# A change to a kernel

A Trainium2 kernel in raw Bass. Each change is traced through the code before it is run; then its result is given, and at the end why.

## The inputs

From the reference program:

~~~python
kernel_name = 'mk_xattn_ffn_d2_seqx_r8_ec6e37'
~~~

The reference program's inputs, by name, type and shape:

~~~text
x: float32 [4, 512, 128]
ctx_1024: float32 [4, 154, 128]
mask_BxS2_if0: int32 [4, 154]
L0_xattn_Wk: float32 [128, 128]
L0_xattn_bk: float32 [128]
L0_xattn_Wv: float32 [128, 128]
L0_xattn_bv: float32 [128]
L0_xattn_Wq: float32 [128, 128]
L0_xattn_bq: float32 [128]
L0_xattn_Woff: float32 [80, 128]
L0_xattn_boff: float32 [80]
L0_xattn_Wo: float32 [128, 128]
L0_xattn_bo: float32 [128]
L0_ffn_gate_w: float32 [32, 128]
L0_ffn_w1: float32 [32, 128, 96]
L0_ffn_w3: float32 [32, 128, 96]
L0_ffn_w2: float32 [32, 96, 128]
L0_ffn_e_bias: float32 [32]
L1_xattn_Wq: float32 [16, 128, 8]
L1_xattn_bq: float32 [16, 8]
L1_xattn_Wk: float32 [16, 128, 8]
L1_xattn_bk: float32 [16, 8]
L1_xattn_Wv: float32 [16, 128, 8]
L1_xattn_bv: float32 [16, 8]
L1_xattn_gamma: float32 [128]
L1_xattn_beta: float32 [128]
L1_ffn_gate_W: float32 [8, 128]
L1_ffn_W_gate: float32 [8, 512, 128]
L1_ffn_W_up: float32 [8, 512, 128]
L1_ffn_W_down: float32 [8, 128, 512]
~~~

## The kernel

This version passes the check below. Parts that the changes do not touch are left out, as marked.

~~~python
import math
from contextlib import ExitStack
import concourse.bass as bass
from concourse import mybir
F32 = mybir.dt.float32
F32R = mybir.dt.float32r
BF16 = mybir.dt.bfloat16
I32 = mybir.dt.int32
U32 = mybir.dt.uint32
ALU = mybir.AluOpType
ACT = mybir.ActivationFunctionType
AX_X = mybir.AxisListType.X
P = 128
B, S, D = 4, 512, 128
# ... lines 15 to 23 left out
E1, F1D = 8, 512
C0 = E0 * I0 // P
C1 = E1 * F1D // P
SINK = 20
EPS = 1e-5
EXP_FLOOR = -87.33654
NT = B * QT
class Steps:
    def __init__(self, eng, sem):
        self.eng, self.sem, self.n = eng, sem, 0
    def tick(self, ins):
        self.n += 1
        return ins.then_inc(self.sem, 1)
    def settle(self):
        if self.n:
            self.eng.wait_ge(self.sem, self.n)
    def link(self, ins):
        self.tick(ins)
        self.settle()
def seq_kernel(nc, a, out):
    ctx = ExitStack()
    with ctx:
        def sb(name, shape, dt=F32, where=ctx):
            return where.enter_context(nc.sbuf_tensor(name, shape, dt))
        def sem(name):
            return ctx.enter_context(nc.semaphore(name))
        PS = ctx.enter_context(nc.psum_tensor("PS", [P, 8, 512], F32))
        ident = sb("ident", [P, P])
# ... lines 52 to 87 left out
        xnT = sb("xnT", [D, S])
        pnT = sb("pnT", [D, S])
        xhi = sb("xhi", [D, S], F32R)
        xlo = sb("xlo", [D, S], F32R)
        cbT = sb("cbT", [3 * 32, S], BF16)
        with ExitStack() as vv_ctx:
            vv1 = sb("vv1", [P, NK, 2, QT * GH, HD], F32, vv_ctx)
        sg = sb("sg", [P, 2, S])
        hh = sb("hh", [P, 2, S])
        yT = sb("yT", [D, S])
# ... lines 98 to 116 left out
        mski = lsb("mski", [HK, M], I32)
# ... lines 118 to 129 left out
        qT = asb("qT", [D, S])
        v0 = asb("v0", [HK, S])
        v1 = asb("v1", [HK, S])
        vi = asb("vi", [HK, S], I32)
        dxf = asb("dxf", [HK, S])
        ibf = asb("ibf", [HK, S], BF16)
        cbc = asb("cbc", [P, GH, S], BF16)
        oh1 = asb("oh1", [P, 2, GH, S], BF16)
        oh2 = asb("oh2", [P, 2, S], BF16)
        gs = asb("gs", [P, 2, S])
# ... lines 140 to 157 left out
        qhi = csb("qhi", [P, 2, S], F32R)
        qtmp = csb("qtmp", [P, NG, S])
        qf = csb("qf", [P, NG, S], F32R)
        Ex2 = csb("Ex2", [P, S])
        ots = csb("ots", [P, S])
# ... lines 163 to 174 left out
        Ex = csb("Ex", [P, GH, S])
        rden = csb("rden", [P, QT, GH])
        c_ctx.close()
        loop_ctx.close()
        f_ctx = ExitStack()
        fsb = lambda name, shape, dt=F32: sb(name, shape, dt, f_ctx)
        wg1h = fsb("wg1h", [D, WSLOTS, F1D], F32R)
        wu1h = fsb("wu1h", [D, WSLOTS, F1D], F32R)
        with ExitStack() as raw_ctx:
            wg1r = sb("wg1r", [D, WSLOTS, F1D], F32, raw_ctx)
            wu1r = sb("wu1r", [D, WSLOTS, F1D], F32, raw_ctx)
        wg1l = fsb("wg1l", [D, WSLOTS, F1D], F32R)
# ... lines 187 to 193 stand in the diff
        sR = fsb("sR", [P, NT, E1])
        sE = fsb("sE", [P, NT, E1])
        sG = fsb("sG", [P, NT, E1])
# ... lines 197 to 203 stand in the diff
        rk2 = fsb("rk2", [P, NT, E1, E1])
        rank = fsb("rank", [P, NT, E1])
        f_ctx.close()
        consts_in = sem("consts_in")
        late_consts_in = sem("late_consts_in")
        experts0_in = sem("experts0_in")
        setup_pool = sem("setup_pool")
        consts_made = sem("consts_made")
        experts0_split = sem("experts0_split")
        experts0_low = sem("experts0_low")
        names = """next_in prev_in residual_made prev_used tails tailp tab_ps tab_f tab_split tab_ready ln_var ln_std xn_ready xnT_ps xnT_ready
# ... lines 215 to 221 stand in the diff
        s = {n: sem(n) for n in names}
        turn_sems = range(s[names[0]].num, s[names[-1]].num + 1)
        assert [s[n].num for n in names] == list(turn_sems)
        go = {e: sem("go_" + e) for e in ("pe", "act", "dve", "pool")}
        expert_in = [sem("expert%d_in" % e) for e in range(E1)]
        experts1_split = sem("experts1_split")
        x_split = sem("x_split")
        sk_dve = sem("sk_dve")
        sk_row_in = sem("sk_row_in")
        sk_row_exp = sem("sk_row_exp")
        sk_row_sum = sem("sk_row_sum")
        sk_row_ln = sem("sk_row_ln")
        sk_part_max = sem("sk_part_max")
        sk_turned = sem("sk_turned")
        sk_col_max = sem("sk_col_max")
        sk_col_spread = sem("sk_col_spread")
        sk_col_in = sem("sk_col_in")
# ... lines 239 to 246 stand in the diff
            eng.drain().then_inc(s["arrived"], 1)
            eng.wait_ge(go[name], 1)
            eng.sem_clear(go[name])
        @block.sync
        def _(sp):
            def load_batch(b):
                sp.dma_start(XI[:], a["x"][bass.ds(b, 1)].rearrange("a (t p) d -> p (a t) d", p=P)).then_inc(s["next_in"], 16)
                sp.dma_start(cpad[:], a["ctxp"][bass.ds(b, 1)].rearrange("a p m -> (a p) m")).then_inc(s["next_in"], 16)
                sp.dma_start(mski[:], a["mask"][bass.ds(b, 1)].rearrange("a p m -> (a p) m")).then_inc(s["next_in"], 16)
# ... lines 256 to 258 left out
            consts = [(ident[:], a["ident"]), (wq0[:], a["wq0"]), (bq0[:], a["bq0"]), (bcol[:], a["bcol"]),
                      (onerow[:], a["onerow"]), (woff[:], a["woff"]), (pcol[:], a["pcol"]), (locrow[:], a["locrow"]),
                      (wkv[:], a["wkv"]), (bkv[:], a["bkv"]), (vrow[:], a["vrow"]), (vtail[:], a["vtail"])]
            assert len(consts) == N_CONSTS
# ... lines 263 to 268 left out
            assert len(late) == N_LATE
# ... lines 270 to 274 left out
            def next_turn():
                sp.wait_ge(s["arrived"], 4)
                sp.sem_clear(turn_sems)
                for e in go:
                    sp.sem_inc(go[e], 1)
# ... lines 280 to 286 left out
            with sp.Fori(1, B - 1) as b:
# ... lines 288 to 294 left out
            load_previous(B - 1)
            sp.wait_ge(s["prev_in"], 16)
            next_turn()
            def load_expert(e):
                w = e % WSLOTS
                cols = slice(e * F1D, (e + 1) * F1D)
                sp.dma_start(wg1r[:, w, :], a["wg1"][:, cols]).then_inc(expert_in[e], 16)
                sp.dma_start(wu1r[:, w, :], a["wu1"][:, cols]).then_inc(expert_in[e], 16)
                sp.dma_start(wd1[:, w], a["wd1"][:, e * (F1D // P):(e + 1) * (F1D // P)]).then_inc(expert_in[e], 16)
            for e in range(WSLOTS):
                load_expert(e)
            next_turn()
            for e in range(WSLOTS, E1):
                sp.wait_ge(s["d_ps"], CHUNKS * B * (e - WSLOTS + 1))
                load_expert(e)
            for i, slot in enumerate(SLOTS):
                sp.wait_ge(s["x_sum"], i + 1)
                sp.dma_start(out[i:i + 1].rearrange("a (t p) d -> p (a t) d", p=P), XR[:, slot * QT:(slot + 1) * QT])\
                  .then_inc(s["out_in"], 16)
            sp.wait_ge(s["out_in"], 16 * B)
        @block.gpsimd
        def _(pool):
# ... lines 317 to 323 left out
            pool.tensor_copy(identb[:], ident[:]).then_inc(consts_made, 1)
            pool.wait_ge(setup_pool, 7)
            def prepare():
                c = Steps(pool, s["pool_step"])
                pool.wait_ge(s["next_in"], 48)
                for n in range(2):
                    src = cpad[:, P + n:P + n + 32].unsqueeze(1).to_broadcast([D, GH, 32])
                    pool.tensor_copy(ctail[:, n, :].rearrange("p (j r) -> p j r", j=GH), src).then_inc(s["tails"], 1)
                for i, ch in enumerate((1, 0)):
# ... lines 333 to 339 left out
            def tail_of_previous():
                pool.tensor_copy(ctailp[:].rearrange("p (j r) -> p j r", j=GH),
                                 cprev[:, P + 1:P + 33].unsqueeze(1).to_broadcast([D, GH, 32])).then_inc(s["tailp"], 1)
            def combine():
                c = Steps(pool, s["comb_step"])
                for g in range(NG - 1):
                    pool.wait_ge(s["coef_ready"], g + 1)
                    w = coef[:, g % 2].rearrange("p k s q -> p (k s q)").unsqueeze(2).to_broadcast([P, NK * 2 * QT * GH, HD])
                    v = vv[g % 2][:].rearrange("p k s q c -> p (k s q) c")
                    pool.tensor_tensor(v, v, w, ALU.mult).then_inc(s["vw_ready"], 1)
                    pool.wait_ge(s["vw_ready"], g + 1)
                    part = vv[g % 2][:].rearrange("p k s q c -> p (k s) (q c)")
                    for n in (5, 2, 1):
                        c.link(pool.tensor_tensor(part[:, 0:n], part[:, 0:n], part[:, n:2 * n], ALU.add))
                        if n == 5:
                            c.link(pool.tensor_tensor(part[:, 0:1], part[:, 0:1], part[:, 4:5], ALU.add))
                    pool.tensor_copy(ctok[:, :, g * GH * HD:(g + 1) * GH * HD],
                                     part[:, 0].rearrange("p (t c) -> p t c", t=QT)).then_inc(s["ctok_pool"], 1)
                    pool.wait_ge(s["ctok_pool"], g + 1)
            def split_queries():
                c = Steps(pool, s["split_step"])
                for g in range(NG):
                    pool.wait_ge(s["q1_ev"], g + 1)
                    c.link(pool.tensor_scalar(qhi[:, g % 2, :], qhi[:, g % 2, :].bitcast(F32), pcol[:, 3:4], None, ALU.mult))
                    pool.tensor_tensor(qf[:, g, :], qtmp[:, g, :], qhi[:, g % 2, :].bitcast(F32), ALU.add)\
                        .then_inc(s["qf_ready"], 1)
            def keep(slot):
                pool.tensor_tensor(XR[:, bass.ds(slot * QT, QT), :], XX[:, QT:],
                                   beta[:].unsqueeze(1).to_broadcast([P, QT, D]), ALU.add).then_inc(s["kept"], 1)
            def add_attention(slot, n):
                pool.wait_ge(s["att_normed"], n)
                pool.tensor_tensor(att[:], att[:], gamma[:].unsqueeze(1).to_broadcast([P, QT, D]), ALU.mult)\
                    .then_inc(s["gamma_step"], 1)
# ... lines 373 to 392 stand in the diff
                pool.wait_ge(x_split, 2 * i + 1)
                pool.tensor_tensor(xlall[:, rows], XT3[:, rows], xhall[:, rows].bitcast(F32), ALU.subtract).then_inc(x_split, 1)
            prepare()
            finish_turn(pool, "pool")
            pool.wait_ge(late_consts_in, 16 * N_LATE)
            pool.tensor_copy(ident3b[:], ident3[:]).then_inc(consts_made, 1)
            combine()
            prepare()
            finish_turn(pool, "pool")
# ... lines 402 to 410 left out
            with pool.Fori(1, B - 1) as b:
                turn_of_loop(b, True)
            turn_of_loop(B - 1, False)
            tail_of_previous()
            keep(0)
            add_attention(B - 1, 1)
            split_queries()
            split_expert(0)
            split_input(0)
            split_input(1)
            pool.wait_ge(s["xnT_ready"], 2)
            split_input(2)
            for e in range(1, WSLOTS):
                split_expert(e)
            pool.wait_ge(s["kept"], 1)
# ... lines 426 to 438 stand in the diff
                if j >= 2:
                    act.wait_ge(s["h_ready"], j - 1)
                act.activation(sg[:, j % 2, :], PS[:, 0, :], ACT.Silu).then_inc(s["sg_ready"], 1)
                between(j)
            act.wait_ge(s["acc_ps"], 1)
            act.copy(yT[:], PS[:, 3, :]).then_inc(s["yT_ready"], 1)
        @block.scalar
        def _(act):
            def deviation(n, tiles=slice(0, 2 * QT)):
                act.wait_ge(s["ln_var"], n)
                act.activation(std[:, tiles], var[:, tiles], ACT.Sqrt).then_inc(s["ln_std"], 1)
            def turned(n, dst, bank):
                act.wait_ge(s["xnT_ps"], n)
                act.copy(dst[:], PS[:, bank, :]).then_inc(s["xnT_ready"], 1)
            def sampling(prev, slot):
                for n in range(NG * NK + 1):
                    if prev and n in DEVIATIONS:
                        i = DEVIATIONS.index(n)
                        deviation(i + 1, slice(QT, 2 * QT) if i == 0 else slice(0, QT))
                    if n < NG * NK:
# ... lines 459 to 461 left out
                        act.copy(cbc[:, 0:2, :], PS[:, 0:2, :]).then_inc(s["ev_a"], 1)
# ... lines 463 to 465 left out
                        act.copy(cbc[:, 2:4, :], PS[:, 2:4, :]).then_inc(s["ev_b"], 1)
                    if n >= 1:
# ... lines 468 to 470 left out
                        act.copy(gs[:, (n - 1) % 2, :], PS[:, 5 + (n - 1) % 2, :]).then_inc(s["g_ev"], 1)
                    if n > NK and n % NK == 2:
                        g = n // NK - 1
                        act.wait_ge(s["sc_in"], g + 1)
                        act.activation(ee[:], sc[:], ACT.Exp, scale=0.5 * INV_SQRT).then_inc(s["sc_exp"], 1)
# ... lines 476 to 481 left out
                act.activation(ee[:], sc[:], ACT.Exp, scale=0.5 * INV_SQRT).then_inc(s["sc_exp"], 1)
# ... lines 483 to 486 left out
                act.mul(ctxT[:], PS[:, 0, :], 0.5).then_inc(s["ctxT_ready"], 1)
                if prev:
                    queries(range(2, NG))
            def finished(slot, n):
                act.wait_ge(s["xnT_ps"], n)
                act.copy(XT3[:, bass.ds(slot * S, S)], PS[:, 0, :])
                act.copy(yT[:], PS[:, 0, :]).then_inc(s["xnT_ready"], 1)
            def keys():
                for g in range(NG):
                    act.wait_ge(s["k1_ps"], 2 * (g // 2) + 2)
                    src = PS[:, K_BANK[g], (g % 2) * 256:(g % 2) * 256 + M]
                    act.activation(ktmp[:, g, :], src, ACT.Identity, bias=bqk1[:, 1, g:g + 1])
                    act.activation(khi[:, g, :], src, ACT.Identity, bias=bqk1[:, 1, g:g + 1]).then_inc(s["k1_ev"], 1)
            def values():
                act.wait_ge(s["v1_ps"], 1)
                act.copy(V1[:], PS[:, 5, :])
                for j in range(GH):
                    r = slice(32 * j, 32 * j + 32)
                    last = act.copy(V2d[r, :, r], PS[r, 6, :].rearrange("p (g j c) -> p g j c", g=NG, j=GH)[:, :, j, :])
                last.then_inc(s["v1_ready"], 1)
            def queries(groups):
                for g in groups:
# ... lines 509 to 511 left out
                    act.activation(qtmp[:, g, :], PS[:, 4 + g, :], ACT.Identity, bias=bqk1[:, 0, g:g + 1])
                    act.activation(qhi[:, g % 2, :], PS[:, 4 + g, :], ACT.Identity, bias=bqk1[:, 0, g:g + 1])\
                       .then_inc(s["q1_ev"], 1)
            def attend(j):
                g, part = (j - S_SLOT) // 3, (j - S_SLOT) % 3
                if j >= S_SLOT and g < NG and part == 0:
# ... lines 518 to 520 left out
                    act.activation(Ex[:, 2:4, :], PS[:, 6:8, :], ACT.Exp, scale=INV_SQRT).then_inc(s["e_b"], 1)
                    act.wait_ge(s["s_c"], g + 1)
                    act.activation(Ex2[:], PS[:, 5, :], ACT.Exp, scale=INV_SQRT).then_inc(s["e_c"], 1)
                if j >= S_SLOT and g < NG and part == 1:
                    act.wait_ge(s["s_a"], g + 1)
                    act.activation(Ex[:, 0:2, :], PS[:, 6:8, :], ACT.Exp, scale=INV_SQRT).then_inc(s["e_a"], 1)
            def prepare(j, ln, turns):
# ... lines 528 to 531 left out
                if j == Q_SLOT:
                    act.wait_ge(s["q_ps"], 1)
                    act.activation(qT[:], PS[:, 4, :], ACT.Identity, bias=bcol[:, 0:1]).then_inc(s["qT_ready"], 1)
            def batch(prev, more=True, slot=None):
                norms, turns = (4, 3) if prev else (1, 1)
                def between(j):
                    if j == 0:
                        act.wait_ge(s["cbT_ps"], 1)
                        act.copy(cbT[:], PS[0:96, 3, :].bitcast(BF16)[:, 0:S]).then_inc(s["cbT_ready"], 1)
# ... lines 541 to 547 left out
                act.copy(xhi[:], PS[:, 0, :]).then_inc(s["xhi_ready"], 1)
# ... lines 549 to 557 left out
            act.copy(wg0h[:], wg0r[:]).then_inc(experts0_split, 1)
            act.copy(wu0h[:], wu0r[:]).then_inc(experts0_split, 1)
# ... lines 560 to 562 left out
            with act.Fori(1, B - 1) as b:
                batch(True, slot=b - 1)
            batch(True, False, B - 2)
# ... lines 566 to 568 left out
            values()
            deviation(2, slice(0, QT))
            deviation(3, slice(0, QT))
            queries(range(NG))
            finished(B - 1, 2)
            for j in range(-1, S_SLOT + 3 * NG + 1):
                attend(j)
            deviation(4, slice(0, QT))
            deviation(5, slice(0, QT))
# ... lines 578 to 625 stand in the diff
                dve.wait_ge(s["sg_ready"], j + 1)
                dve.wait_ge(s["gu_ps"], j + 1)
                dve.tensor_tensor(sg[:, j % 2, :], sg[:, j % 2, :], PS[:, 1, :], ALU.mult).then_inc(s["h_used"], 1)
                dve.wait_ge(s["h_used"], j + 1)
                if j >= 2:
                    dve.wait_ge(s["d_ps"], j - 1)
                dve.tensor_tensor(hh[:, j % 2, :], sg[:, j % 2, :], PS[:, 2, :], ALU.mult).then_inc(s["h_ready"], 1)
                between(j)
        @block.vector
        def _(dve):
            dve.wait_ge(consts_in, 16 * N_CONSTS)
            dve.wait_ge(setup_pool, 7)
            def norm_stats(c, src, tiles):
# ... lines 639 to 645 left out
                dve.tensor_scalar(var[:, r], mv[:, r, 1], EPS, None, ALU.add).then_inc(s["ln_var"], 1)
            def norm_apply(c, src, dst, tiles, n):
                r = slice(tiles[0], tiles[-1] + 1)
                dve.wait_ge(s["ln_std"], n)
                c.link(dve.reciprocal(rstd[:, r], std[:, r]))
                for t in tiles:
                    last = dve.tensor_scalar(dst[:, t, :], src[:, t, :], mv[:, t, 0:1], rstd[:, t:t + 1],
                                             ALU.subtract, ALU.mult)
                return last
            def prepare(c, j, ln):
# ... lines 656 to 661 left out
                if j == TURN_SLOT:
                    c.link(dve.tensor_copy(mskf[:], mski[:]))
                    c.link(dve.reduce_sum(len3[:, 0:1], mskf[:], AX_X))
                    c.tick(dve.tensor_scalar(len3[:, 1:2], len3[:, 0:1], -1.0, float(M - 1), ALU.mult, ALU.add))
                    c.link(dve.tensor_scalar(len3[:, 2:3], len3[:, 0:1], float(M - 1), None, ALU.subtract))
                    c.link(dve.reciprocal(len3[:, 3:4], len3[:, 1:2]))
# ... lines 668 to 671 left out
                if j == OFF_SLOT:
                    dve.wait_ge(s["off_ps"], 1)
                    dve.tensor_scalar(v0[:], PS[0:HK, 4, :], bcol[0:HK, 1:2], pcol[0:HK, 2:3], ALU.add, ALU.add)\
                       .then_inc(s["off_read"], 1)
                    dve.wait_ge(s["off_read"], 1)
                    c.link(dve.tensor_tensor(v0[:], v0[:], locrow[:], ALU.add))
                if j == OFF_SLOT + 1:
                    c.link(dve.tensor_scalar(vi[:], v0[:], rlength, None, ALU.mult))
                    c.link(dve.scalar_tensor_tensor(out=v0[:], in0=vi[:], scalar=minus_length, in1=v0[:], op0=ALU.mult, op1=ALU.add))
                if j == OFF_SLOT + 2:
                    c.link(dve.tensor_scalar(v1[:], v0[:], rlength, 0.0, ALU.mult, ALU.is_lt))
                    c.link(dve.scalar_tensor_tensor(out=v0[:], in0=v1[:], scalar=length, in1=v0[:], op0=ALU.mult, op1=ALU.add))
                if j == OFF_SLOT + 3:
                    c.link(dve.tensor_scalar(v0[:], v0[:], float(M) / (M - 1), -0.5, ALU.mult, ALU.add))
# ... lines 686 to 689 left out
                if j == OFF_SLOT + 5:
                    c.tick(dve.tensor_scalar(ibf[:], v1[:], 1.0, None, ALU.add))
# ... lines 692 to 702 left out
                if j == DX_SLOT:
                    dve.wait_ge(s["tab_ready"], 1)
                    for h in range(GH):
                        r = slice(32 * h, 32 * h + 32)
                        for p in range(3):
                            c.tick(dve.tensor_copy(T2[r, p, :, r], T1[r, p, 1, :].rearrange("p (g h c) -> p g h c", g=NG, h=GH)[:, :, h, :]))
# ... lines 709 to 720 left out
            def costs(c, slot, n):
                dve.wait_ge(s["cost_out"], n)
                dve.tensor_scalar(CST[:, bass.ds(slot * QT, QT), :], PS[:, 1, 0:QT * E1].rearrange("p (t e) -> p t e", t=QT),
                                  -20.0, None, ALU.mult).then_inc(s["cost_read"], 1)
            def sampling(c, prev, slot):
# ... lines 726 to 735 left out
                def weights(g):
# ... lines 737 to 744 left out
                    dve.tensor_tensor(w[:, :, 1, :], w[:, :, 0, :], dxg[:, g], ALU.mult).then_inc(s["coef_ready"], 1)
# ... lines 746 to 797 left out
                else:
                    for n, (high, low, raw) in enumerate(((wg0h, wg0l, wg0r), (wu0h, wu0l, wu0r))):
                        dve.wait_ge(experts0_split, n + 1)
                        dve.tensor_tensor(low[:], raw[:], high[:].bitcast(F32), ALU.subtract).then_inc(experts0_low, 1)
# ... lines 802 to 804 left out
                dve.sem_inc(s["residual_made"], 1)
# ... lines 806 to 828 left out
            def split_keys(c):
                dve.wait_ge(s["k1_ev"], NG)
                for j in range(GH):
                    r = slice(32 * j, 32 * j + 32)
                    dve.scalar_tensor_tensor(out=Kbd[r, :, j, 0:M], in0=khi[r].bitcast(F32), scalar=pcol[r, 4:5],
                                             in1=ktmp[r], op0=ALU.mult, op1=ALU.add)
                    last = dve.scalar_tensor_tensor(out=Kb2[r, :, 32 * j:32 * j + M - P], in0=khi[r, :, P:M].bitcast(F32),
                                                    scalar=pcol[r, 4:5], in1=ktmp[r, :, P:M], op0=ALU.mult, op1=ALU.add)
                last.then_inc(s["kbd_ready"], 1)
            def attend(c, j):
                for n, (kind, g, t) in enumerate(MAX_UNITS):
                    if MX_SLOT + n // MX_PER != j:
                        continue
                    bank = 4 + 2 * (n % 2)
                    dve.wait_ge(s["mx_ps"], n + 1)
                    if kind == "turn":
                        dve.tensor_tensor(qf[:, g, :], qf[:, g, :].bitcast(F32), PS[:, bank, :], ALU.add).then_inc(s["mx_used"], 1)
                        continue
                    src = PS[:, bank:bank + 2, :].rearrange("p a (j m) -> p (a j) m", j=2)[:, :, 0:M]
                    dve.reduce_max(nmx[:, t, :], src, AX_X).then_inc(s["mx_used"], 1)
                    if t == QT - 1:
                        dve.wait_ge(s["mx_used"], n + 1)
                        nm = NMp[:, g % 2].rearrange("p t (j c) -> p t j c", j=GH)
                        c.link(dve.tensor_scalar(nmh[:], nmx[:], -1.0, None, ALU.mult))
                        dve.tensor_copy(nm[:, :, :, 24], nmh[:].bitcast(F32))
                        dve.scalar_tensor_tensor(out=nm[:, :, :, 25], in0=nmx[:], scalar=-1.0, in1=nmh[:].bitcast(F32),
                                                 op0=ALU.mult, op1=ALU.subtract).then_inc(s["nm_ready"], 1)
                        dve.wait_ge(s["nm_ready"], g + 1)
                g, part = (j - S_SLOT) // 3, (j - S_SLOT) % 3
                if j > S_SLOT and part == 0 and g <= NG:
# ... lines 859 to 861 left out
                    c.link(dve.reciprocal(rden[:], pt[:, :, :, HD]))
                    av = att[:, :, m * GH * HD:(m + 1) * GH * HD].rearrange("p t (j c) -> p t j c", j=GH)
                    for t in range(QT):
                        last = dve.tensor_tensor(av[:, t], pt[:, t, :, 0:HD],
                                                 rden[:, t, :].unsqueeze(2).to_broadcast([P, GH, HD]), ALU.mult)
                    last.then_inc(s["att_step"], 1)
                if j >= S_SLOT and part == 2 and g < NG:
# ... lines 869 to 872 left out
            def batch(b, prev, more=True):
# ... lines 874 to 889 left out
                dve.wait_ge(s["yt_ps"], 1)
                if prev:
                    dve.wait_ge(s["kept"], 1)
                c.link(dve.tensor_tensor(XX[:, QT:], XX[:, 0:QT], PS[:, 0, :].rearrange("p (t d) -> p t d", t=QT), ALU.add))
# ... lines 894 to 900 left out
            with dve.Fori(1, B - 1) as b:
                batch(b, True)
            batch(B - 1, True, False)
# ... lines 904 to 909 left out
            residual_stats(c, B - 1, 1)
            residual_normed(c, B - 1, 3)
            costs(c, B - 1, 1)
# ... lines 913 to 919 left out
            residual_normed(c, 0, 5)
            costs(c, 0, 2)
            finish_turn(dve, "dve")
            c = Steps(dve, sk_dve)
            dve.memset(onesm[:], 1.0).then_inc(sk_ones, 1)
            dve.wait_ge(sk_ones, 1)
            c.tick(dve.memset(scol[:, 2:4, :], 0.0))
            c.link(dve.tensor_copy(sT[:], CST[:]))
            m, rowsum, v, logsum = srow[:, 0, :], srow[:, 1, :], scol[:, 3, :], scol[:, 2, :]
# ... lines 929 to 936 stand in the diff
                c.link(dve.reduce_max(m, sR[:], AX_X))
                dve.tensor_tensor(sR[:], sR[:], over_experts(m), ALU.subtract).then_inc(sk_row_in, 1)
                dve.wait_ge(sk_row_in, it + 1)
                dve.reduce_max(scol[:, 0, :], sR[:].rearrange("p t e -> p e t"), AX_X).then_inc(sk_part_max, 1)
            def row_sums(it):
                dve.wait_ge(sk_turned, it + 1)
                dve.reduce_max(smx[:], PS[0:E1, 0, 0:P], AX_X).then_inc(sk_col_max, 1)
                dve.wait_ge(sk_row_exp, it + 1)
                c.link(dve.reduce_sum(rowsum, sE[:], AX_X))
                if it == SINK - 1:
                    dve.sem_inc(sk_row_sum, 1)
                c.tick(dve.reciprocal(srow[:, 3, :], rowsum))
            def columns_in(it):
                dve.wait_ge(sk_col_spread, it + 1)
                dve.tensor_tensor(sQ[:], sR[:], over_tokens(PS[:, 0, P:P + E1]), ALU.subtract).then_inc(sk_col_in, 1)
                c.link(dve.tensor_tensor(v, v, PS[:, 0, P:P + E1], ALU.add))
                c.tick(dve.tensor_tensor(sT[:], CST[:], over_tokens(v), ALU.subtract))
# ... lines 954 to 966 stand in the diff
                if n == 4:
                    dve.wait_ge(sk_row_exp, SINK + 1)
                    c.link(dve.tensor_tensor(sE[:], sE[:], rank[:], ALU.mult))
                if 5 <= n < 5 + NT // 2:
                    for t in range(2 * (n - 5), 2 * (n - 5) + 2):
                        mine = sE[:, t, :].unsqueeze(2).to_broadcast([P, E1, E1])
                        other = sE[:, t, :].unsqueeze(1).to_broadcast([P, E1, E1])
                        dve.tensor_tensor(rk1[:, t], other, mine, ALU.is_gt)
                        last = dve.tensor_tensor(rk2[:, t], other, mine, ALU.is_ge)
                    c.tick(last)
# ... lines 977 to 981 left out
                if n == 6 + NT // 2:
                    c.link(dve.tensor_tensor(r2, r2, lower[:].unsqueeze(1).to_broadcast([P, NT, E1 * E1]), ALU.mult))
                if n == 7 + NT // 2:
                    c.link(dve.tensor_tensor(r2, r2, r1, ALU.add))
                if n == 8 + NT // 2:
                    c.link(dve.reduce_sum(rank[:], rk2[:], AX_X))
                if n == 9 + NT // 2:
                    c.link(dve.tensor_scalar(sR[:], rank[:], 0.0, None, ALU.is_equal))
                    c.link(dve.tensor_scalar(rank[:], rank[:], 1.0, None, ALU.is_equal))
                    c.link(dve.tensor_tensor(sR[:], sR[:], sE[:, :, 0:1].to_broadcast([P, NT, E1]), ALU.mult))
                    c.link(dve.tensor_tensor(rank[:], rank[:], sE[:, :, 1:2].to_broadcast([P, NT, E1]), ALU.mult))
                    c.link(dve.tensor_tensor(sR[:], sR[:], rank[:], ALU.add))
            def add_result(r):
                e, slot = UNITS[RESULTS[r]]
                dve.wait_ge(s["yt_ps"], r + 1)
                if r:
                    dve.wait_ge(s["y_added"], r)
                for t in range(QT):
                    row = slot * QT + t
                    last = dve.scalar_tensor_tensor(out=XR[:, row, :], in0=PS[:, 0, t * P:(t + 1) * P],
                                                    scalar=sR[:, row, e:e + 1], in1=XR[:, row, :], op0=ALU.mult, op1=ALU.add)
                last.then_inc(s["y_added"], 1)
# ... lines 1004 to 1026 stand in the diff
                    transport(n)
                for r, when in enumerate(RESULTS_AT):
                    if when == n:
                        add_result(r)
            for r, when in enumerate(RESULTS_AT):
                if when == N_CHUNKS:
                    add_result(r)
        def pe_ffn(pe, chunks, wgh, wgl, wuh, wul, wd, turn_weights, between):
            def down(j):
                pe.wait_ge(s["h_ready"], j + 1)
                pe.matmul(PS[:, 3, :], wd[:, j, :], hh[:, j % 2, :], start=(j == 0), stop=(j == chunks - 1),
                          skip_group_check=True).then_inc(s["d_ps"], 1)
            for j in range(chunks):
                cs = slice(j * P, (j + 1) * P)
                if j >= 1:
                    pe.wait_ge(s["sg_ready"], j)
                for n, (w, x) in enumerate(((wgh, xhi), (wgh, xlo), (wgl, xhi))):
                    last = pe.matmul(PS[:, 0, :], w[:, cs], x[:], start=(n == 0), stop=(n == 2))
                last.then_inc(s["g_in"], 1)
                if j >= 1:
                    pe.wait_ge(s["h_used"], j)
                for n, (w, x) in enumerate(((wuh, xhi), (wuh, xlo), (wul, xhi))):
# ... lines 1049 to 1051 left out
                if j >= 1:
                    pe.wait_ge(s["h_ready"], j)
                for i in range(GH):
                    e = (GH * j + i) // (I0 // 32)
                    last = pe.matmul(PS[32 * i:32 * i + 32, 2, :], ident3b[:, e:e + 1].to_broadcast([96, 32]),
                                     cbT[:], start=True, stop=True)
                last.then_inc(s["gu_ps"], 1)
# ... lines 1059 to 1062 left out
            pe.wait_ge(s["d_ps"], chunks)
            pe.sem_inc(s["acc_ps"], 1)
            pe.wait_ge(s["yT_ready"], 1)
            for t in range(QT):
                last = pe.transpose(PS[:, 0, t * P:(t + 1) * P], yT[:, t * P:(t + 1) * P], ident[:])
            last.then_inc(s["yt_ps"], 1)
        @block.tensor
        def _(pe):
            pe.wait_ge(consts_in, 16 * N_CONSTS)
            pe.wait_ge(consts_made, 1)
            def turn(norms, t0, bank):
                pe.wait_ge(s["xn_ready"], norms)
                for t in range(QT):
                    last = pe.transpose(PS[:, bank, t * P:(t + 1) * P], xn[:, t0 + t, :], ident[:])
# ... lines 1077 to 1087 left out
            def prepare(j, norms, turns, prev):
# ... lines 1089 to 1107 left out
                for i, ch in enumerate((1, 0)):
                    if j == TABLE_SLOTS[i]:
# ... lines 1110 to 1112 left out
                        elif prev:
# ... lines 1114 to 1223 left out
            def attend(j):
                for n, (kind, g, t) in enumerate(MAX_UNITS):
# ... lines 1226 to 1233 left out
                    if kind == "turn":
                        pe.wait_ge(s["nm_ready"], g + 1)
                        for t in range(QT):
                            last = pe.transpose(PS[:, bank, t * P:(t + 1) * P], NMp[:, g % 2, t, :], ident[:])
# ... lines 1238 to 1244 left out
                g, part = (j - S_SLOT) // 3, (j - S_SLOT) % 3
                if j > S_SLOT and part == 0 and g <= NG:
                    m = g - 1
                    pe.wait_ge(s["ot_ev"], m + 1)
                    for t in range(QT):
                        last = pe.transpose(PS[:, 4, t * P:(t + 1) * P], ots[:, t * P:(t + 1) * P], ident[:])
                    last.then_inc(s["ott_ps"], 1)
                if j >= S_SLOT and g < NG and part == 0:
# ... lines 1253 to 1258 left out
                if j >= S_SLOT and g < NG and part == 1:
# ... lines 1260 to 1263 left out
                if j >= S_SLOT and g < NG and part == 2:
# ... lines 1265 to 1273 left out
            def batch(prev, more=True):
# ... lines 1275 to 1300 left out
                if prev:
                    pe.sem_inc(s["prev_used"], 1)
# ... lines 1303 to 1314 left out
            with pe.Fori(1, B - 1) as b:
# ... lines 1316 to 1329 left out
            def down(n):
                u, i = n // CHUNKS, n % CHUNKS
                pe.wait_ge(s["h_ready"], n + 1)
                if i == 0 and u >= 2:
                    pe.wait_ge(s["y_stored"], u - 1)
                pe.matmul(PS[:, 6 + u % 2, :], wd1[:, UNITS[u][0] % WSLOTS, i, :], hq[:, n % 4, :], start=(i == 0),
                          stop=(i == CHUNKS - 1), skip_group_check=True).then_inc(s["d_ps"], 1)
            def turn_result(r):
                pe.wait_ge(s["y_stored"], RESULTS[r] + 1)
# ... lines 1339 to 1345 stand in the diff
                e, slot = UNITS[u]
                cs, rows = slice(i * P, (i + 1) * P), slice(slot * S, (slot + 1) * S)
                if i == 0:
# ... lines 1349 to 1361 stand in the diff
                    last = pe.matmul(PS[:, 3 + n % 3, :], w[:, e % WSLOTS, cs], x[:, rows], start=(m == 0), stop=(m == 2))
# ... lines 1363 to 1382 stand in the diff
            for n in range(N_CHUNKS - LAG, N_CHUNKS):
                down(n)
            for r, when in enumerate(RESULTS_AT):
                if when == N_CHUNKS:
                    turn_result(r)
N_CONSTS, N_LATE = 12, 15
K_BANK = [3, 3, 2, 2]
MX_SLOT, MX_PER, S_SLOT = -1, 3, 6
NORM_SLOT, TURN_SLOT, Q_SLOT, QT_SLOT, OFF_SLOT, TABLE_SLOTS, DX_SLOT = 6, 8, 10, 11, 13, (14, 16), 19
DEVIATIONS = (1, 4, 11)
SLOTS = [1, 2, 3, 0]
# ... lines 1394 to 1404 stand in the diff
    _free = [u for u in _queue if CHUNKS * u + CHUNKS + LAG + 1 <= _n or _n == N_CHUNKS]
    for _u in _free if _n == N_CHUNKS else _free[:1]:
# ... lines 1407 to 1412 stand in the diff
    MAX_UNITS += [("max", _g, 0), ("max", _g, 1)]
    if _g >= 1:
        MAX_UNITS.append(("turn", _g - 1, 0))
    MAX_UNITS += [("max", _g, 2), ("max", _g, 3)]
MAX_UNITS.append(("turn", NG - 1, 0))
_OUTS = [((B, S, D), "float32")]
def _layout(x, ctx_1024, mask_BxS2_if0, **w):
    import numpy as np
    f = np.float32
# ... lines 1422 to 1427 left out
    a["ident"] = np.eye(P, dtype=f)
# ... lines 1429 to 1437 left out
    a["locrow"] = np.tile(np.arange(S, dtype=f), (HK, 1))
    a["erow"] = np.tile(np.arange(32, dtype=f), (P, 1))
    a["lower"] = np.tile(np.tril(np.ones((E1, E1), f), -1).reshape(1, -1), (P, 1))
# ... lines 1441 to 1475 left out
    cp = np.zeros((B, D, CW), f)
# ... lines 1477 to 1493 left out
~~~

## The check

Each version is built for the chip and then run in the instruction-level simulator with its race detector on. The run must end, and the outputs must be finite and agree with the reference within bounds. A version can fail by a data race, a semaphore race, a deadlock, NaN or inf, wrong values, a read of memory that it has not written, or a refusal by the build. The simulator fills memory that was never written with NaN and refuses most reads of bytes that still belong to an earlier tile.

## Change 1, to the kernel above

~~~diff
--- before.py
+++ after.py
@@ -187,7 +187,6 @@
         wu1l = fsb("wu1l", [D, WSLOTS, F1D], F32R)
         wd1 = fsb("wd1", [P, WSLOTS, F1D // P, D])
         xhall = fsb("xhall", [D, B * S], F32R)
-        er = fsb("er", [P, 3, S])
         gS = fsb("gS", [P, 3, S])
         hq = fsb("hq", [P, 4, S])
         yS = fsb("yS", [D, N_STORED + 4, S])
@@ -197,7 +196,7 @@
         sQ = fsb("sQ", [P, NT, E1])
         sT = fsb("sT", [P, NT, E1])
         srow = fsb("srow", [P, 4, NT])
-        scol = fsb("scol", [P, 4, E1])
+        scol = fsb("scol", [P, 6, E1])
         smx = fsb("smx", [E1, 1])
         onesm = fsb("onesm", [P, P])
         rk1 = fsb("rk1", [P, NT, E1, E1])
@@ -215,7 +214,7 @@
             q_ps qT_ready qhg_ready off_ps off_read off_ready dxT_ps dxg_ready
             bc_a bc_b bc_c ev_a ev_b oh_a oh_b oh_c g_ps g_ev pt_ps pt_used sc_in sc_exp coef_ready vw_ready ctok_pool ctok_ready
             ctxT_ps ctxT_ready y_ps xhi_ready xlo_ready lg_ps score_in cb3_ready cbT_ps cbT_ready
-            gu_ps g_in sg_ready h_used h_ready d_ps g_read e_ready r_ready p_ready up_ps y_stored y_added acc_ps yT_ready yt_ps x_sum
+            gu_ps g_in sg_ready h_used h_ready d_ps g_read up_ps y_stored y_added acc_ps yT_ready yt_ps x_sum
             q1_ps q1_ev k1_ps k1_ev v1_ps v1_ready kbd_ready qf_ready mx_ps mx_used nm_ready qn_ready cost_out x3_ready
             s_a s_b s_c e_a e_b e_c ot_ps ot_ev ott_ps att_step att_normed gamma_step cost_read kept out_in
             act_step dve_step pool_step comb_step split_step arrived""".split()
@@ -239,8 +238,9 @@
         sk_col_exp = sem("sk_col_exp")
         sk_part_sum = sem("sk_part_sum")
         sk_col_sum = sem("sk_col_sum")
-        sk_col_ln = sem("sk_col_ln")
         sk_ones = sem("sk_ones")
+        sk_log_in = sem("sk_log_in")
+        sk_log_exp = sem("sk_log_exp")
         block = ctx.enter_context(nc.Block())
         INV_SQRT = 1.0 / math.sqrt(HD)
         def finish_turn(eng, name):
@@ -373,20 +373,14 @@
                 pool.wait_ge(s["gamma_step"], n)
                 rows = bass.ds(slot * QT, QT)
                 pool.tensor_tensor(XR[:, rows, :], XR[:, rows, :], att[:], ALU.add).then_inc(s["x3_ready"], 1)
-            def split_step(e, step):
-                w, done = e % WSLOTS, 4 * e + step
-                high, low, raw = ((wg1h, wg1l, wg1r), (wu1h, wu1l, wu1r))[step // 2]
-                if step == 0:
-                    pool.wait_ge(expert_in[e], 48)
-                if step % 2 == 0:
+            def split_expert(e):
+                w = e % WSLOTS
+                pool.wait_ge(expert_in[e], 48)
+                for n, (high, low, raw) in enumerate(((wg1h, wg1l, wg1r), (wu1h, wu1l, wu1r))):
                     pool.tensor_copy(high[:, w, :], raw[:, w, :]).then_inc(experts1_split, 1)
-                else:
-                    pool.wait_ge(experts1_split, done)
+                    pool.wait_ge(experts1_split, 4 * e + 2 * n + 1)
                     pool.tensor_tensor(low[:, w, :], raw[:, w, :], high[:, w, :].bitcast(F32), ALU.subtract)\
                         .then_inc(experts1_split, 1)
-            def split_expert(e):
-                for step in range(4):
-                    split_step(e, step)
             def split_input(i):
                 rows = slice(SLOTS[i] * S, (SLOTS[i] + 1) * S)
                 pool.tensor_copy(xhall[:, rows], XT3[:, rows]).then_inc(x_split, 1)
@@ -426,13 +420,8 @@
             add_attention(0, 2)
             finish_turn(pool, "pool")
             split_input(3)
-            for n in range(N_SIGMOID):
-                pool.wait_ge(s["r_ready"], n + 1)
-                pool.tensor_tensor(gS[:, n % 3, :], gS[:, n % 3, :], er[:, n % 3, :], ALU.mult).then_inc(s["p_ready"], 1)
-                for e in range(WSLOTS, E1):
-                    step, odd = divmod(n - CHUNKS * B * (e - WSLOTS + 1) - 8, 2)
-                    if not odd and 0 <= step < 4:
-                        split_step(e, step)
+            for e in range(WSLOTS, E1):
+                split_expert(e)
         def act_ffn(act, chunks, between):
             for j in range(chunks):
                 act.wait_ge(s["g_in"], j + 1)
@@ -578,48 +567,42 @@
             finished(0, 3)
             finish_turn(act, "act")
             c = Steps(act, s["act_step"])
-            act.preload_act_table_set("natural_log_exp_and_others")
-            act.wait_ge(sk_ones, 1)
+            act.preload_act_table_set("exp_and_others")
             def gate(n):
-                g, e = gS[:, n % 3, :], er[:, n % 3, :]
                 act.wait_ge(s["g_in"], n + 1)
                 if n >= 3:
                     act.wait_ge(s["h_ready"], n - 2)
-                if n < N_SIGMOID:
-                    if n >= 3:
-                        act.wait_ge(s["p_ready"], n - 2)
-                    c.tick(act.copy(g, PS[:, 1 + n % 2, :]))
-                    act.activation(e, PS[:, 1 + n % 2, :], ACT.Exp, scale=-1.0).then_inc(s["g_read"], 1)
-                    act.wait_ge(s["g_read"], n + 1)
-                    act.activation(e, e, ACT.Identity, bias=onesm[:, 0:1]).then_inc(s["e_ready"], 1)
+                g = gS[:, n % 3, :]
+                if n < N_TANH:
+                    act.activation(g, PS[:, 1 + n % 2, :], ACT.Tanh, scale=0.5).then_inc(s["sg_ready"], 1)
                 else:
                     act.activation(g, PS[:, 1 + n % 2, :], ACT.Silu).then_inc(s["sg_ready"], 1)
             def store_result(u):
                 act.wait_ge(s["d_ps"], CHUNKS * (u + 1))
                 if u >= N_STORED + 4:
-                    act.wait_ge(s["yt_ps"], RESULTS.index(u - 4) + 1)
-                act.copy(yS[:, STORE(u), :], PS[:, 6 + u % 2, :]).then_inc(s["y_stored"], 1)
+                    act.wait_ge(s["yt_ps"], u - N_STORED - 3)
+                act.mul(yS[:, STORE[u], :], PS[:, 6 + u % 2, :], 0.5 if u < N_TANH // CHUNKS else 1.0).then_inc(s["y_stored"], 1)
             for n in range(N_CHUNKS):
                 gate(n)
-                for it in range(SINK):
-                    if n == CHUNKS * it + 7:
-                        act.wait_ge(sk_col_sum, it + 1)
-                        act.activation(scol[:, 2, :], PS[:, 0, P + E1:P + 2 * E1], ACT.Ln).then_inc(sk_col_ln, 1)
-                for it in range(SINK):
-                    if n == CHUNKS * it + 3:
-                        act.wait_ge(sk_row_in, it + 1)
-                        act.activation(sE[:], sR[:], ACT.Exp).then_inc(sk_row_exp, 1)
-                    if n == CHUNKS * it + 5:
-                        act.wait_ge(sk_col_in, it + 1)
-                        act.activation(sG[:], sQ[:], ACT.Exp).then_inc(sk_col_exp, 1)
-                        if it == SINK - 1:
-                            act.wait_ge(sk_row_sum, 1)
-                            act.activation(srow[:, 2, :], srow[:, 1, :], ACT.Ln).then_inc(sk_row_ln, 1)
-                if n == N_SIGMOID - 1:
+                it, part = n // CHUNKS, n % CHUNKS
+                if 1 <= it <= SINK and part == 0:
+                    for i in range(2):
+                        act.wait_ge(sk_log_in, 2 * it - 1 + i)
+                        act.activation(scol[:, 4, :], scol[:, 2, :], ACT.Exp, scale=-1.0).then_inc(sk_log_exp, 1)
+                if n == CHUNKS * SINK:
+                    act.wait_ge(sk_row_sum, 1)
+                    act.activation(srow[:, 2, :], srow[:, 1, :], ACT.Ln).then_inc(sk_row_ln, 1)
+                if it < SINK and part == 1:
+                    act.wait_ge(sk_row_in, it + 1)
+                    act.activation(sE[:], sR[:], ACT.Exp).then_inc(sk_row_exp, 1)
+                if it < SINK and part == 3:
+                    act.wait_ge(sk_col_in, it + 1)
+                    act.activation(sG[:], sQ[:], ACT.Exp).then_inc(sk_col_exp, 1)
+                if n == N_TANH - 1:
                     act.wait_ge(sk_row_in, SINK + 1)
                     act.activation(sE[:], sR[:], ACT.Exp).then_inc(sk_row_exp, 1)
-                if n > CHUNKS and n % CHUNKS == 2:
-                    store_result(n // CHUNKS - 1)
+                if n >= CHUNKS and part == LAG - 1:
+                    store_result(it - 1)
             store_result(N_UNITS - 1)
         def dve_ffn(dve, chunks, between):
             for j in range(chunks):
@@ -929,8 +912,6 @@
             over_experts = lambda x: x.unsqueeze(2).to_broadcast([P, NT, E1])
             over_tokens = lambda x: x.unsqueeze(1).to_broadcast([P, NT, E1])
             def rows_in(it):
-                if it >= 1:
-                    dve.wait_ge(sk_col_ln, it)
                 c.link(dve.tensor_tensor(sR[:], sT[:], over_tokens(logsum), ALU.subtract))
                 if it >= 1:
                     c.tick(dve.tensor_tensor(v, v, logsum, ALU.add))
@@ -954,13 +935,23 @@
             def column_sums(it):
                 dve.wait_ge(sk_col_exp, it + 1)
                 c.link(dve.tensor_tensor(sG[:], sG[:], over_experts(srow[:, 3, :]), ALU.mult))
-                dve.reduce_sum(scol[:, 1, :], sG[:].rearrange("p t e -> p e t"), AX_X).then_inc(sk_part_sum, 1)
+                dve.reduce_sum(scol[:, 5, :], sG[:].rearrange("p t e -> p e t"), AX_X).then_inc(sk_part_sum, 1)
+            def column_logs(it):
+                total, y, e = scol[:, 1, :], scol[:, 2, :], scol[:, 4, :]
+                dve.wait_ge(sk_col_sum, it + 1)
+                c.link(dve.tensor_copy(total, PS[:, 0, P + E1:P + 2 * E1]))
+                dve.tensor_scalar(y, total.bitcast(I32), LN_SLOPE, LN_OFFSET, ALU.mult, ALU.add).then_inc(sk_log_in, 1)
+                for i in range(2):
+                    dve.wait_ge(sk_log_exp, 2 * it + i + 1)
+                    c.link(dve.tensor_tensor(e, e, total, ALU.mult))
+                    c.link(dve.scalar_tensor_tensor(out=y, in0=e, scalar=-1.0, in1=y, op0=ALU.add, op1=ALU.add))
+                    if i == 0:
+                        dve.sem_inc(sk_log_in, 1)
             def transport(n):
                 n -= CHUNKS * SINK
                 if n == 0:
                     dve.wait_ge(sk_row_ln, 1)
                     c.link(dve.tensor_tensor(sQ[:], sQ[:], over_experts(srow[:, 2, :]), ALU.subtract))
-                    dve.wait_ge(sk_col_ln, SINK)
                     c.link(dve.tensor_tensor(sR[:], sQ[:], over_tokens(logsum), ALU.subtract))
                     dve.sem_inc(sk_row_in, 1)
                     c.link(dve.tensor_scalar(rank[:], sR[:], EXP_FLOOR, None, ALU.is_ge))
@@ -1004,23 +995,19 @@
                 if r in SLOT_DONE:
                     dve.wait_ge(s["y_added"], r + 1)
                     dve.sem_inc(s["x_sum"], 1)
-            def hidden(n):
-                if n < N_SIGMOID:
-                    dve.wait_ge(s["p_ready"], n + 1)
-                else:
-                    dve.wait_ge(s["sg_ready"], n - N_SIGMOID + 1)
+            for n in range(N_CHUNKS):
+                g = gS[:, n % 3, :]
+                dve.wait_ge(s["sg_ready"], n + 1)
+                if n < N_TANH:
+                    dve.scalar_tensor_tensor(out=g, in0=g, scalar=1.0, in1=PS[:, 1 + n % 2, :], op0=ALU.add, op1=ALU.mult)\
+                       .then_inc(s["g_read"], 1)
+                    if n >= CHUNKS and n % CHUNKS == 0 and n <= CHUNKS * SINK:
+                        column_logs(n // CHUNKS - 1)
+                    dve.wait_ge(s["g_read"], n + 1)
                 dve.wait_ge(s["up_ps"], n + 1)
                 if n >= 4:
                     dve.wait_ge(s["d_ps"], n - 3)
-                dve.tensor_tensor(hq[:, n % 4, :], gS[:, n % 3, :], PS[:, 3 + n % 3, :], ALU.mult).then_inc(s["h_ready"], 1)
-            for n in range(-1, N_CHUNKS):
-                if n + 1 < N_SIGMOID:
-                    e = er[:, (n + 1) % 3, :]
-                    dve.wait_ge(s["e_ready"], n + 2)
-                    dve.reciprocal(e, e).then_inc(s["r_ready"], 1)
-                if n < 0:
-                    continue
-                hidden(n)
+                dve.tensor_tensor(hq[:, n % 4, :], g, PS[:, 3 + n % 3, :], ALU.mult).then_inc(s["h_ready"], 1)
                 if n < CHUNKS * SINK:
                     (rows_in, row_sums, columns_in, column_sums)[n % CHUNKS](n // CHUNKS)
                 else:
@@ -1339,7 +1326,7 @@
                 if r:
                     pe.wait_ge(s["y_added"], r)
                 for t in range(QT):
-                    last = pe.transpose(PS[:, 0, t * P:(t + 1) * P], yS[:, STORE(RESULTS[r]), t * P:(t + 1) * P], ident[:])
+                    last = pe.transpose(PS[:, 0, t * P:(t + 1) * P], yS[:, STORE[RESULTS[r]], t * P:(t + 1) * P], ident[:])
                 last.then_inc(s["yt_ps"], 1)
             for n in range(N_CHUNKS):
                 u, i = n // CHUNKS, n % CHUNKS
@@ -1349,13 +1336,15 @@
                     pe.wait_ge(expert_in[e], 48)
                     pe.wait_ge(experts1_split, 4 * e + 4)
                     pe.wait_ge(x_split, 2 * SLOTS.index(slot) + 2)
-                if 2 <= n < N_SIGMOID + 2:
-                    pe.wait_ge(s["g_read"], n - 1)
-                elif n >= 2:
-                    pe.wait_ge(s["sg_ready"], n - 1 - N_SIGMOID)
+                if n >= 2:
+                    pe.wait_ge(s["g_read"] if n < N_TANH + 2 else s["sg_ready"], n - 1)
                 for m, (w, x) in enumerate(((wg1h, xhall), (wg1h, xlall), (wg1l, xhall))):
                     last = pe.matmul(PS[:, 1 + n % 2, :], w[:, e % WSLOTS, cs], x[:, rows], start=(m == 0), stop=(m == 2))
                 last.then_inc(s["g_in"], 1)
+                if i == 0 and 1 <= u <= SINK:
+                    pe.wait_ge(sk_part_sum, u)
+                    pe.matmul(PS[:, 0, P + E1:P + 2 * E1], onesm[:], scol[:, 5, :], start=True, stop=True)\
+                      .then_inc(sk_col_sum, 1)
                 if n >= 3:
                     pe.wait_ge(s["h_ready"], n - 2)
                 for m, (w, x) in enumerate(((wu1h, xhall), (wu1h, xlall), (wu1l, xhall))):
@@ -1363,20 +1352,13 @@
                 last.then_inc(s["up_ps"], 1)
                 if n >= LAG:
                     down(n - LAG)
-                for it in range(SINK):
-                    if n == CHUNKS * it + 6:
-                        pe.wait_ge(sk_part_sum, it + 1)
-                        pe.matmul(PS[:, 0, P + E1:P + 2 * E1], onesm[:], scol[:, 1, :], start=True, stop=True)\
-                          .then_inc(sk_col_sum, 1)
-                    if n == CHUNKS * it + 3:
-                        if it:
-                            pe.wait_ge(sk_col_ln, it)
-                        pe.wait_ge(sk_part_max, it + 1)
-                        pe.transpose(PS[0:E1, 0, 0:P], scol[:, 0, :], ident[:]).then_inc(sk_turned, 1)
-                    if n == CHUNKS * it + 4:
-                        pe.wait_ge(sk_col_max, it + 1)
-                        pe.matmul(PS[:, 0, P:P + E1], smx[:].to_broadcast([E1, P]), ident[0:E1, 0:E1], start=True, stop=True)\
-                          .then_inc(sk_col_spread, 1)
+                if i == 1 and u < SINK:
+                    pe.wait_ge(sk_part_max, u + 1)
+                    pe.transpose(PS[0:E1, 0, 0:P], scol[:, 0, :], ident[:]).then_inc(sk_turned, 1)
+                if i == 2 and u < SINK:
+                    pe.wait_ge(sk_col_max, u + 1)
+                    pe.matmul(PS[:, 0, P:P + E1], smx[:].to_broadcast([E1, P]), ident[0:E1, 0:E1], start=True, stop=True)\
+                      .then_inc(sk_col_spread, 1)
                 for r, when in enumerate(RESULTS_AT):
                     if when == n:
                         turn_result(r)
@@ -1394,11 +1376,11 @@
 WSLOTS = 5
 CHUNKS = F1D // P
 N_UNITS, N_CHUNKS, N_STORED = E1 * B, E1 * B * CHUNKS, WSLOTS * B
-N_SIGMOID = CHUNKS * SINK + 6
-LAG = 3
+N_TANH = CHUNKS * (SINK + 1)
+LN_SLOPE, LN_OFFSET = math.log(2.0) / 2**23, -(127 + 0.043) * math.log(2.0)
+LAG = 2
 RESULTS_FROM = CHUNKS * SINK + 10 + NT // 2
 UNITS = [(e, slot) for e in range(WSLOTS) for slot in SLOTS] + [(e, slot) for slot in SLOTS for e in range(WSLOTS, E1)]
-STORE = lambda u: u if u < N_STORED else N_STORED + u % 4
 RESULTS, RESULTS_AT = [], []
 _queue = [u for slot in SLOTS for u, unit in enumerate(UNITS) if unit[1] == slot]
 for _n in range(RESULTS_FROM, N_CHUNKS + 1):
@@ -1407,6 +1389,9 @@
         _queue.remove(_u)
         RESULTS.append(_u)
         RESULTS_AT.append(_n)
+STORE = list(range(N_STORED + 4))
+STORE += [STORE[RESULTS[u - N_STORED - 4]] for u in range(N_STORED + 4, N_UNITS)]
+assert all(RESULTS_AT[u - N_STORED - 4] < CHUNKS * (u + 1) for u in range(N_STORED + 4, N_UNITS))
 SLOT_DONE = [max(r for r, u in enumerate(RESULTS) if UNITS[u][1] == slot) for slot in SLOTS]
 MAX_UNITS = []
 for _g in range(NG):
~~~

### Trace

1. The hunks in order.
 - Buffers: `er` is removed; `scol` grows from [P,4,E1] to [P,6,E1] (64 bytes more, against 6144 bytes freed by `er`).
 - Semaphores: `e_ready r_ready p_ready` and `sk_col_ln` go; `sk_log_in` and `sk_log_exp` come.
 - Pool: `split_step` becomes `split_expert`; the `p_ready` multiply goes; experts 5..7 are split in a plain loop after `split_input(3)`.
 - Scalar: Exp/Identity gating becomes Tanh for n < N_TANH = 4·21 = 84, then Silu; `store_result` gains a 0.5 factor and `STORE[u]`; the Ln of column sums becomes two Exp calls per iteration on `scol[:,4]`.
 - Vector: `column_logs` with Newton steps; `hidden` is replaced by (tanh+1)·gate on `gS`.
 - Tensor: bank 1/2 reuse waits, the column-sum matmul moved to i == 0, LAG 3 to 2.
 - Tables: `STORE` becomes a list with an assert.

2. Gate arithmetic. silu(x) = 0.5·x·(1+tanh(x/2)). Scalar writes tanh(0.5x); Vector computes (t+1)·x = 2·silu. The down result is doubled, and `store_result` multiplies by 0.5 for `u < N_TANH // CHUNKS` = 21, so units 0..20, chunks 0..83. This agrees exactly with n < 84.

3. Banks 1/2. For n < 84 the last reader is Vector, incrementing `g_read`. Tensor at n waits `g_read >= n-1` for n < 86, so n = 85 waits 84, the final `g_read` value (chunk 83). At n = 86 it waits `sg_ready >= 85`, chunk 84's Silu. `sg_ready` counts every chunk. Could Scalar and Vector share bank 1+n%2? Vector waits `sg_ready >= n+1` first, and Scalar's next use of that bank needs `g_in` n+3, behind `g_read`. Closed.

4. `gS` slot n%3: Scalar at n ≥ 3 waits `h_ready >= n-2`, chunk n-3's final read. Vector reads g after `g_read >= n+1`. For Silu chunks `sg_ready` covers it. Are `sg_ready`, `h_ready` and the rest zero at the start? They lie inside `turn_sems`, cleared by `next_turn`, as before. The names' numbering assert still holds if names stay contiguous.

5. `store_result`: it is called when n ≥ 4 and part == LAG-1 = 1, u = it-1. At n = 5 it waits `d_ps >= 4`. Tensor issues down(3) at n = 5, after its gate and up matmuls for n = 5. down(3) needs h_ready 4. up at n = 5 waits h_ready 3; gate at n = 5 waits g_read 4. Scalar has already issued gate(5), needing g_in 6 and h_ready 3. No cycle. Tensor down(n) for i==0, u ≥ 2 waits `y_stored >= u-1`: down(8) at n = 10 waits y_stored 1, stored at n = 5. The loop closes.

6. hq slot n%4: Vector waits `d_ps >= n-3`; down(n-4) issued at Tensor n-2. Closed.

7. Column sums on Tensor at n = 4u, u = 1..20. Trip u = 1, n = 4: after gate(4) it waits `sk_part_sum >= 1`, from Vector `column_sums(0)` run at n = 3 after hq(3). That needs up_ps 4, Tensor n = 3, before; and `sk_col_exp >= 1`, Scalar at n = 3 after gate(3), which needs `sk_col_in` from Vector n = 2, which needs `sk_col_spread` from Tensor n = 2. Tensor there waits `sk_col_max`, from Vector row_sums(0) at n = 1, which needs sk_turned (Tensor n = 1) and sk_row_exp (Scalar n = 1) from rows_in at n = 0. Tensor n = 1 waits sk_part_max 1 from Vector n = 0. Does Tensor n = 1 block anything Vector n = 0 needs? Vector n = 0 needs up_ps 1 and sg_ready 1. No.

8. Vector at n = 4: waits sg_ready 5, computes g, then column_logs(0), waiting `sk_col_sum >= 1`, met by Tensor n = 4 before up(4). The matmul precedes the up matmuls, whose wait `h_ready >= 2` is met. column_logs then writes y, `sk_log_in` = 1, waits `sk_log_exp >= 1`. Scalar at n = 4 after gate(4) waits 2·1-1+0 = 1, does Exp, then waits 2; Vector increments to 2 for i == 0 after its link. For it = 2: the waits are 3 and 4; Vector gives 3 by `.then_inc` and 4 by `sem_inc`. Vector waits sk_log_exp 2·1+0+1 = 3 and 4. Counts agree. On trip n = 80, it = 20: waits 39, 40; column_logs(19) waits 39, 40. n = 80 < 84, inside the `if`. Closed.

9. Is y complete at the sem_inc? `c.link` waits on the Steps semaphore; the sem_inc is after that wait. Is e read by Vector, then overwritten by Scalar? The e read by the y update is linked before sem_inc. For the next iteration, `sk_log_in` rises later. The multiply reads `total`, linked. The `tensor_scalar` into y is followed by Vector's y read only after sk_log_exp. Closed.

10. Does Vector's bank-0 read race Tensor's bank-0 writes? Tensor's transpose for u at n = 4u+1 waits `sk_part_max >= u+1`, from rows_in(u) at n = 4u, after column_logs in Vector order, whose reads were linked. The column-sum matmul at n = 4u waits sk_part_sum u, after columns_in(u-1) whose two PSUM reads: the `sQ` read increments sk_col_in, the `v` read is linked. smx read: the spread matmul waits sk_col_max. At the next spread the columns P..P+E1 were read. First result transposes start later than n = 80+10+8 = 98, beyond column_logs(19). `sk_col_max` signals the reduce from bank 0. Closed.

11. `scol` rows: 0 part max, 1 total, 2 logsum y, 3 v, 4 e, 5 part sum. Memset covers 2:4, so logsum is 0 at rows_in(0). Row 4 is first written by Scalar. Row 5 is overwritten by column_sums(it) after sk_col_sum of it-1, since Vector waited. rows_in reads logsum linked; its `v` update is `c.tick`, and logsum is next overwritten four chunks later, after later links settle it. Row 0 rewritten at rows_in(u) after sk_turned u was waited.

12. Legality and numerics: `total.bitcast(I32)` is an int32 view read by Vector and converted to fp32, then multiplied by ln2/2^23 and offset: ln approx. Rounding of an integer near 1.06e9 to 24 bits loses up to 32 units, about 3e-6, harmless. Error of the linear log: log2(1+m)-m lies in 0..0.086; with 0.043, about ±0.03 in ln. Newton: y' = y + S·e^-y - 1; an error d gives about d²/2 = 4.5e-4, then 1e-7. Correct, within exp's ULP error (165 ULP, mean 25). Does the scale order matter? `e*total` then -1 + y: right. The value S is positive, provided sums do not underflow; column sums include a max-normalised exponent times 1/rowsum, with rowsum between 1 and 8, so at least 1/8.

13. Row Ln: Scalar at n = 80 waits `sk_row_sum >= 1`, incremented at row_sums(19), n = 77. It reads srow row 1 linked. sk_row_ln is waited in transport(0) at n = 80. Scalar does the two logs first at n = 80, Vector does column_logs(19) before hq and transport. No circle. Row 3's reciprocal is a tick, closed by the following linked writes before column_sums.

14. Scalar at n = 83 waits `sk_row_in >= 21`, incremented in transport(0) at Vector n = 80, and writes sE. Vector's sE reader at transport n = 4, chunk 84, waits sk_row_exp 21. Between, transport 0..3 use rank and sR; the sR read by Exp must precede overwriting at transport 9+NT/2. Closed. SK_row_exp: 20 loop increments plus one.

15. STORE. Result order is now indexed by age: unit u ≥ 24 takes the slot of RESULTS[u-24] and waits `yt_ps >= u-N_STORED-3` = u-23. For u = 24: yt_ps ≥ 1, transpose of result 0. Does each slot get reused once per freed result? Yes, distinct results free distinct slots, though a result must be a unit already stored; STORE[RESULTS[k]] needs RESULTS[k] < u at list evaluation. The comprehension `[STORE[...] for u in ...]` is evaluated completely before `+=`, so STORE has only 24 entries then; RESULTS[0..7] must all be below 24.

16. RESULTS_FROM = 80+10+8 = 98 with NT = 16. Units after 20: slot 1 holds experts 5,6,7 (u = 20,21,22), then slot 2 (23..25). `_queue` for slot 1: u = 0,4,8,12,16,20,21,22, then slot 2: 1,5,... Eight indices 0..7 are u = 0,4,8,12,16,20,21,22, if taken one per chunk. Free at 98 needs 4u+7 ≤ 98, u ≤ 22. All are free, so RESULTS_AT is 98..105. All below 24. Assert: u = 24: 98 < 100; 25: 99 < 104; 31: 105 < 128. Passes.

17. Does the yt wait deadlock? store_result(24) is at n = 101 on Scalar; transpose of result 0 is on Tensor at n = 98. It needs y_stored 1. Fine. Result 7 (u = 22) at 105 waits y_stored 23, Scalar n = 93. Result r needs y_added r from Vector at the earlier chunk. sR ready: transport index 9+8 = 17, chunk 97, before 98.

18. Later results near the end: for u up to 30, y_stored at Scalar n = 4u+5, result at n ≥ 4u+7; unit 31 is stored and turned after the loops, the transpose behind `y_stored >= 32`. Closed.

19. Sync and Pool: sync's expert loads for e ≥ 5 wait `d_ps >= 16(e-4)`; raw slot w = e-5 is rewritten. high/low of slot 0 is overwritten by Pool after expert_in[5] = 48, loaded after d_ps ≥ 16, i.e. down(15), issued at Tensor n = 17 after all expert-0 matmuls. Expert 0's raw reads by Pool finished since Tensor waited experts1_split 4. `wd1` slot is free too. Expert 6 waits d_ps 32: expert 1's chunks 16..31. experts1_split waits 4e+2n+1: e = 5, n = 0 gives 21; after 20 earlier, yes. n = 1 gives 23. Tensor waits 4e+4. Expert 5 is needed at unit 20. Initial splits of 1..4 call split_expert(e) still. Is the Pool copy-write of `low` cross-core? It reads its own partitions, and its read of `high` is behind the `experts1_split` wait for 4e+2n+1. Fine.

20. Activation tables: `preload_act_table_set("exp_and_others")`; exp and tanh share it. Ln and Silu need other sets; Ln at n = 80 needs a load, normally placed by the compiler. After it, Tanh at 81 returns. A missing table is a speed matter only if loads are inserted. `act.wait_ge(sk_ones, 1)` is removed; Scalar no longer reads onesm; Tensor reads `onesm` after sk_part_sum, from Vector, which waited sk_ones. Closed.

21. The scalar_tensor_tensor with one PSUM input, out = g in place elementwise, is legal. `LN_OFFSET` and `LN_SLOPE` are module names defined before the call. Tensor's `LAG = 2`: final downs 126,127. Down(n-2) waits h_ready n-1 whereas up(n) waited n-2; h(n-2) needs Vector n-2, up_ps n-1. No cycle. At n = 4u Vector also needs sk_col_sum, issued earlier in the same chunk; h_ready(4u) is waited only at n = 4u+2. Up bank 3+n%3: h_ready n-2. Closed. At n = 2, Tensor waits sk_col_max after down(0): Vector n = 1 work. Fine.

22. Weighing: counts, banks and slots close. The riskiest new access is bank 0's column-sum read beside the next transpose, closed by `c.link(dve.tensor_copy(total, ...))` before rows_in raises `sk_part_max`. The remaining risk is tolerance in the ranking, or the int32-view read. The forecast is a pass.

Verdict before the run: it passes the check (chance of passing: 82 in 100).

### Result

The version passed the check.

## Why change 1 passed

A near version deadlocked:

~~~text
DeadlockException: Deadlock detected!
simulate(): machine quiescent with 14 timeline(s) still parked — deadlock:
  Core 0: PE waits for DVE, DVE waits for ACT, ACT waits for PE.
  The program has branches, so an instruction said to be still to come may never run.
  Core 0: PE is stuck at I-11629 (Matmult, kernel.py:1329): y_added (Sem167) is 4 and must be >= 5. DVE I-5997 (TensorScalarPtr, kernel.py:992) would add 1, but comes 6 instructions after I-5990, where DVE is stuck; 27 more instructions would add to it.
[cut]
~~~

From that version to this one:

~~~diff
--- before.py
+++ after.py
@@ -581,6 +581,6 @@
                 act.wait_ge(s["d_ps"], CHUNKS * (u + 1))
                 if u >= N_STORED + 4:
-                    act.wait_ge(s["yt_ps"], RESULTS.index(u - 4) + 1)
-                act.mul(yS[:, STORE(u), :], PS[:, 6 + u % 2, :], 0.5 if u < N_TANH // CHUNKS else 1.0).then_inc(s["y_stored"], 1)
+                    act.wait_ge(s["yt_ps"], u - N_STORED - 3)
+                act.mul(yS[:, STORE[u], :], PS[:, 6 + u % 2, :], 0.5 if u < N_TANH // CHUNKS else 1.0).then_inc(s["y_stored"], 1)
             for n in range(N_CHUNKS):
                 gate(n)
@@ -1327,5 +1327,5 @@
                     pe.wait_ge(s["y_added"], r)
                 for t in range(QT):
-                    last = pe.transpose(PS[:, 0, t * P:(t + 1) * P], yS[:, STORE(RESULTS[r]), t * P:(t + 1) * P], ident[:])
+                    last = pe.transpose(PS[:, 0, t * P:(t + 1) * P], yS[:, STORE[RESULTS[r]], t * P:(t + 1) * P], ident[:])
                 last.then_inc(s["yt_ps"], 1)
             for n in range(N_CHUNKS):
@@ -1382,5 +1382,4 @@
 RESULTS_FROM = CHUNKS * SINK + 10 + NT // 2
 UNITS = [(e, slot) for e in range(WSLOTS) for slot in SLOTS] + [(e, slot) for slot in SLOTS for e in range(WSLOTS, E1)]
-STORE = lambda u: u if u < N_STORED else N_STORED + u % 4
 RESULTS, RESULTS_AT = [], []
 _queue = [u for slot in SLOTS for u, unit in enumerate(UNITS) if unit[1] == slot]
@@ -1391,4 +1390,7 @@
         RESULTS.append(_u)
         RESULTS_AT.append(_n)
+STORE = list(range(N_STORED + 4))
+STORE += [STORE[RESULTS[u - N_STORED - 4]] for u in range(N_STORED + 4, N_UNITS)]
+assert all(RESULTS_AT[u - N_STORED - 4] < CHUNKS * (u + 1) for u in range(N_STORED + 4, N_UNITS))
 SLOT_DONE = [max(r for r, u in enumerate(RESULTS) if UNITS[u][1] == slot) for slot in SLOTS]
 MAX_UNITS = []
~~~

The tightest place is `yS` slot reuse. `store_result(24)` runs on Scalar at chunk 101. It now waits on `act.wait_ge(s["yt_ps"], u - N_STORED - 3)`, which is `yt_ps >= 1`. Result 0 gives that at Tensor chunk 98. `STORE[RESULTS[u - N_STORED - 4]]` hands unit 24 exactly that result's slot. Unit 31 needs `yt_ps >= 8`, reached at chunk 105.

The near version tied unit 24 to unit 20's slot through `RESULTS.index(u - 4) + 1`. Unit 20 is result 5, so Scalar at chunk 101 waited for `yt_ps >= 6`. Tensor turns result 5 at chunk 103, after `pe.wait_ge(s["y_added"], r)` with r = 5. The fifth `y_added` comes from `add_result(4)` at Vector chunk 102, behind a wait for `sg_ready >= 103`. Scalar would signal that in `gate(102)`, behind the blocked store.

This matches the message: `y_added` is 4 and must be 5, with PE waiting for DVE, DVE for ACT and ACT for PE. The message does not print the semaphores of the DVE and ACT waits; those two are likely, from the code.

The rule comes from the code: each queue issues in order, so a store may wait only for a result reachable without that queue's later work.

The trace in hindsight. The forecast was right. Steps 15 to 17 decided it: slots by result age, and 98 before 101.

Step 12, "with 0.043, about ±0.03 in ln", is false. `LN_OFFSET` subtracts 0.043 from a line that already lies low, so the error is one-sided, about 0.030 to 0.089 below. Its "4.5e-4, then 1e-7" is then at worst about 4e-3, then 9e-6.

Step 10, "start later than n = 80+10+8 = 98", is false: `RESULTS_AT[0]` is 98, still after `column_logs(19)` at chunk 80.

Step 20's table loads rest on the Trainium skill, page "ScalarE: Activation LUTs": a pass of the compiler back end puts a load before every activation that needs one. The result settles step 22's tolerance doubt for the simulator and this input only; the chip is not run.

To carry over. When a store on an in-order queue waits for a buffer slot to be freed, work out at which chunk the freeing event occurs and whether it needs later work of that same queue. When a slot map changes, check that the wait count names the same result whose slot is reused.
